# A change to a kernel

A Trainium2 kernel in Tile. Each change is traced through the code before it is run; then its result is given, and at the end why.

## The inputs

The reference program's inputs, by name, type and shape:

~~~text
x: float32 [4, 512, 128]
ctx_1024: float32 [4, 77, 128]
mask_1x1xSxS2_ik1: int32 [1, 1, 512, 77]
mask_BxS2_bf1: bool [4, 77]
L0_attn_W_charge: float32 [1, 128]
L0_attn_b_charge: float32 [1]
L0_attn_W_shell: float32 [64, 128]
L0_attn_b_shell: float32 [64]
L0_attn_omega: float32 [32, 64]
L0_attn_rff_bias: float32 [32]
L0_attn_W_combine: float32 [64, 320]
L0_attn_W_v: float32 [128, 128]
L0_attn_b_v: float32 [128]
L0_attn_W_out: float32 [128, 128]
L0_attn_b_out: float32 [128]
L0_attn_log_temp: float32 []
L0_xattn_w_q: float32 [128, 128]
L0_xattn_w_k: float32 [128, 128]
L0_xattn_w_v: float32 [128, 128]
L0_xattn_w_o: float32 [128, 128]
L0_ffn_W_r: float32 [128, 128]
L0_ffn_W_k: float32 [128, 128]
L0_ffn_W_v: float32 [128, 128]
L0_ffn_mu_r: float32 [128]
L0_ffn_mu_k: float32 [128]
L1_attn_w_qkv: float32 [384, 128]
L1_attn_w_proj: float32 [128, 128]
L1_attn_b_proj: float32 [128]
L1_xattn_W: float32 [128, 256]
L1_xattn_b: float32 [128]
L1_ffn_ln_g: float32 [128]
L1_ffn_ln_b: float32 [128]
L1_ffn_router_w: float32 [128, 8]
L1_ffn_up_W: float32 [8, 128, 512]
L1_ffn_up_b: float32 [8, 512]
L1_ffn_down_W: float32 [8, 512, 128]
L1_ffn_down_b: float32 [8, 128]
L1_ffn_spec0_W: float32 [2, 512, 512]
L1_ffn_spec0_b: float32 [2, 512]
L1_ffn_ln0_g: float32 [2, 512]
L1_ffn_ln0_b: float32 [2, 512]
L1_ffn_spec1a_W: float32 [2, 512, 256]
L1_ffn_spec1a_b: float32 [2, 256]
L1_ffn_spec1b_W: float32 [2, 256, 512]
L1_ffn_spec1b_b: float32 [2, 512]
L1_ffn_ln1_g: float32 [2, 512]
L1_ffn_ln1_b: float32 [2, 512]
L1_ffn_spec2_W: float32 [2, 512, 512]
L1_ffn_spec2_b: float32 [2, 512]
L2_attn_Wq: float32 [128, 128]
L2_attn_bq: float32 [128]
L2_attn_Wk: float32 [128, 128]
L2_attn_bk: float32 [128]
L2_attn_Wv: float32 [128, 128]
L2_attn_bv: float32 [128]
L2_attn_Wo: float32 [128, 128]
L2_attn_bo: float32 [128]
L2_xattn_g_x: float32 [128]
L2_xattn_b_x: float32 [128]
L2_xattn_g_l: float32 [128]
L2_xattn_b_l: float32 [128]
L2_xattn_w_q: float32 [128, 512]
L2_xattn_w_kv: float32 [128, 1024]
L2_xattn_w_out: float32 [512, 128]
L2_xattn_g_o: float32 [128]
L2_xattn_b_o: float32 [128]
L2_ffn_clip_x: float32 [1]
L2_ffn_clip_down: float32 [1]
L2_ffn_w_gate: float32 [352, 128]
L2_ffn_w_up: float32 [352, 128]
L2_ffn_w_down: float32 [128, 352]
L3_attn_w_qkv: float32 [384, 128]
L3_attn_w_proj: float32 [128, 128]
L3_xattn_Wq: float32 [128, 128]
L3_xattn_bq: float32 [128]
L3_xattn_Wk: float32 [128, 128]
L3_xattn_bk: float32 [128]
L3_xattn_Wv: float32 [128, 128]
L3_xattn_bv: float32 [128]
L3_xattn_Wo: float32 [128, 128]
L3_xattn_bo: float32 [128]
L3_ffn_router_w: float32 [8, 128]
L3_ffn_experts_bias: float32 [8]
L3_ffn_w1: float32 [8, 128, 256]
L3_ffn_w3: float32 [8, 128, 256]
L3_ffn_w2: float32 [8, 256, 128]
L3_ffn_sw1: float32 [1, 128, 256]
L3_ffn_sw3: float32 [1, 128, 256]
L3_ffn_sw2: float32 [1, 256, 128]
~~~

## The kernel

This version passes the check below. Parts that the changes do not touch are left out, as marked.

~~~python
import math
from contextlib import ExitStack, contextmanager
import numpy as np
import concourse.bass as bass
import concourse.tile as tile
from concourse import mybir
from concourse.masks import make_identity
F32 = mybir.dt.float32
F32R = mybir.dt.float32r
BF16 = mybir.dt.bfloat16
I32 = mybir.dt.int32
U8 = mybir.dt.uint8
# ... lines 13 to 15 left out
PSUM = bass.MemoryType.PSUM
DRAM = bass.MemoryType.DRAM
B, N, D, L = 4, 512, 128, 77
# ... lines 19 to 21 left out
CAP1 = (512, 256, 256, 1024, 512, 512, 256, 1536)
def T(a):
    return np.ascontiguousarray(np.asarray(a).T)
def layout(i):
    A = {}
# ... lines 27 to 36 left out
        A[name] = np.ascontiguousarray(np.concatenate([np.asarray(p) for p in parts], axis=1))
# ... lines 38 to 49 left out
    wo = np.asarray(i["L2_xattn_w_out"]).reshape(4, 128, D).transpose(1, 0, 2).reshape(128, 4 * D)
    pack("w_x2", [i["L2_xattn_w_q"], i["L2_xattn_w_kv"], wo])
# ... lines 52 to 57 left out
    for k, nm in (("s0", "spec0_W"), ("s1a", "spec1a_W"), ("s1b", "spec1b_W"), ("s2", "spec2_W"), ("dn", "down_W")):
        w = np.asarray(i["L1_ffn_" + nm])
        e, f, g = w.shape
# ... lines 61 to 69 left out
    def col(nm, v):
# ... lines 71 to 76 left out
        names[nm] = (sum(q.shape[1] for q in cols), k)
        cols.append(c.T)
# ... lines 79 to 104 left out
    def row(nm, v):
        v = np.asarray(v).reshape(1, -1)
        rn[nm] = (sum(q.shape[1] for q in rows), v.shape[1])
        rows.append(v)
# ... lines 109 to 127 left out
class K:
    def __init__(self, tc, A, names, rn, ctx):
        self.tc, self.nc, self.A, self.names, self.rn, self.ctx = tc, tc.nc, A, names, rn, ctx
        self.uid = 0
        p = lambda **k: ctx.enter_context(tc.tile_pool(**k))
        self.cp = p(name="const", bufs=1)
        self.sp = p(name="state", bufs=1)
        self.wk, self.mm, self.ne = None, self.mm1, 8
        self.dr = p(name="dr", bufs=1, space=DRAM)
    def nm(self, s="t"):
        self.uid += 1
        return f"{s}_{self.uid}"
# ... lines 140 to 147 stand in the diff
    def st(self, shape, tag, dt=F32, bufs=None):
        kw = {} if bufs is None else {"bufs": bufs}
        return self.sp.tile(list(shape), dt, tag=tag, name=self.nm(tag), **kw)
    def et(self):
        return self.w([128, N], "e", bufs=self.ne)
    def ring(self):
        r = (self.sm, self.sx, self.pa, self.sm, self.ot, self.sx, self.sm, self.mm1)
        self.rpos = getattr(self, "rpos", -1) + 1
        return r[self.rpos % 8]()
    def mm1(self):
        return self.ps.tile([128, 512], F32, tag="mm", name=self.nm("mm"), bufs=self.nb["mm"])
    def pa(self):
        return self.ps.tile([128, 512], F32, tag="pa", name=self.nm("pa"), bufs=self.nb["pa"])
    def sm(self):
        return self.ps.tile([128, 512], F32, tag="sm", name=self.nm("sm"), bufs=self.nb["sm"])
    def sx(self):
        return self.ps.tile([128, 512], F32, tag="sx", name=self.nm("sx"), bufs=self.nb["sx"])
    def ot(self):
        return self.ps.tile([128, 512], F32, tag="ot", name=self.nm("ot"), bufs=self.nb["ot"])
    def dram(self, shape, dt, tag, bufs=1):
        return self.dr.tile(list(shape), dt, tag=tag, name=self.nm(tag), bufs=bufs)
    def col(self, nm, p=128, j=0):
        o, k = self.names[nm]
        return self.cols[:p, o + j : o + j + 1]
    def row(self, nm):
        o, k = self.rn[nm]
        return self.rows[:, o : o + k]
    def rowb(self, nm, t):
        o, k = self.rn[nm]
        return self.rows[:, o : o + k].unsqueeze(1).to_broadcast([128, t, k])
    def setup(self):
        nc, A = self.nc, self.A
# ... lines 180 to 185 left out
        self.cols = self.c(A["cols"].shape)
        nc.sync.dma_start(self.cols, A["cols"])
        self.rows = self.c([128, A["rows"].shape[1]])
        nc.sync.dma_start(self.rows, A["rows"].to_broadcast([128, A["rows"].shape[1]]))
# ... lines 190 to 202 left out
    def load(self, nm, tag=None):
        t = self.t1(self.A[nm].shape)
        self.nc.scalar.dma_start(t, self.A[nm])
        return t
# ... lines 207 to 212 left out
    def norm_stats(self, y, n, w, p=128):
        nc = self.nc
        s6 = self.w([128, 4, 6], "s6", bufs=3)[:p, :n]
        mv = self.w([128, 4, 2], "mv", bufs=3)[:p, :n]
        for t in range(n):
            nc.vector.bn_stats(s6[:, t], y[:, t])
            nc.vector.bn_aggr(mv[:, t], s6[:, t])
# ... lines 220 to 242 left out
    def residual(self, b, p, bias=None, last=False):
# ... lines 244 to 250 left out
        nc.vector.tensor_tensor(y, p.rearrange("p (t d) -> p t d", d=D), x, ALU.add)
        yield
        yield from self.finish(b, y, last)
    def tok_out(self, lhsT, w):
        p = self.mm()
        for t in range(NT):
# ... lines 257 to 262 stand in the diff
            with self.tc.tile_pool(name="p_" + name, bufs=1, space=PSUM, reuse_waits="tile") as q:
# ... lines 264 to 323 stand in the diff
                self.mm = self.mm1
    def l0_attn_prep(self):
        nc, A = self.nc, self.A
        self.wa0 = self.load("w_a0")
        self.om4 = self.load("om4")
        self.wcm = self.t1([128, 3, 64])
# ... lines 330 to 352 left out
    def l0_attn(self):
# ... lines 354 to 356 left out
        def one(b):
# ... lines 358 to 421 left out
            for t in range(NT):
# ... lines 423 to 436 left out
                eT = self.w([128, N], "eT")
                nc.scalar.copy(eT[:, :n], p[:, :n])
                yield
                po = self.mm()
                for c in range(t + 1):
                    nc.tensor.matmul(po[:, :128], v[:, c], eT[:, c * 128 : (c + 1) * 128], start=(c == 0), stop=(c == t))
                nc.scalar.copy(oT[:, t * 128 : n], po[:, :128])
                yield
            yield from self.residual(b, self.tok_out(oT, wa[:, 320:448]), "bo0")
        merge([(one(b), 1) for b in range(B)])
    def stacks(self, nslot, dk):
        nc = self.nc
        nz = 2 if dk == 8 else 1
        self.stk = [(self.t1([128, 8, N], BF16), self.t1([128, 8, nz, N], BF16)) for _ in range(nslot)]
        self.va = [self.t1([128, NT, 128 // dk, 32]) for _ in range(2)]
        one2 = float(np.array([0x3F803F80], np.uint32).view(np.float32)[0])
        for i, (q, k) in enumerate(self.stk):
            if nz == 1:
                nc.vector.memset(k[96:128].bitcast(F32), one2)
            else:
                nc.vector.memset(q[32:64].bitcast(F32), 0.0)
            for z in range(nz if nz == 2 else 0):
                nc.vector.memset(k[64 - 64 * z : 128 - 64 * z, :, z].bitcast(F32), 0.0)
                nc.vector.memset(k[64 * z + 32 : 64 * z + 64, :, z].bitcast(F32), one2)
            if i < 2:
                nc.gpsimd.memset(self.va[i], 0.0)
                nc.gpsimd.memset(self.va[i][:, :, :, dk : dk + 1], 1.0)
        self.nitem = 0
# ... lines 465 to 468 left out
    def stack(self, dst, f, dk, n, tag, rev):
        nc = self.nc
        H = 128 // dk
# ... lines 472 to 478 left out
        sc = self.dram([H, 3, dk, n], BF16, tag + "d", bufs=3)
# ... lines 480 to 490 left out
    def max_rows(self, m, q, dk, parts):
        nc = self.nc
        nz = 2 if dk == 8 else 1
        H = 8 * nz
        mT = self.sm()
        for t in range(NT):
            nc.tensor.transpose(mT[:H, t * 128 : (t + 1) * 128], m[:, t], self.ident)
        rest = mT[:H]
        for i in range(parts):
            c = self.w([16, N], f"mrow{i}", BF16)[:H]
# ... lines 501 to 504 left out
            if i + 1 < parts:
                r = self.w([16, N], f"mrest{i}", bufs=1)[:H]
                nc.vector.tensor_tensor(r, rest, c, ALU.subtract)
                rest = r
    def row_max(self, q, k, nk, parts, mask=None):
# ... lines 510 to 512 left out
        for t in range(NT):
            ts = slice(t * 128, (t + 1) * 128)
            for h0 in range(0, 8, hb):
                hs = min(hb, 8 - h0)
                ps = [self.sm() for _ in range(2)]
                for z in range(2):
                    if mask is not None:
                        nc.tensor.matmul(ps[z][:, : hs * nk], mask[0][:, ts], mask[1][:, : hs * nk], start=True, stop=False)
                for i in range(hs):
                    for z in range(2):
                        nc.tensor.matmul(
                            ps[z][:, i * nk : (i + 1) * nk],
                            q[: 64 * z + 48, h0 + i, ts],
# ... lines 526 to 536 left out
    def weigh(self, o, q, k, nk, parts, va, mask=None):
# ... lines 538 to 540 left out
        for g in range(0, 16, 4):
            ot = self.ot()
            for ci, (c, kn) in enumerate(kcs):
                es = []
                for h in range(g, g + 4):
                    s = self.sx()
# ... lines 547 to 551 left out
                    es.append(e)
# ... lines 553 to 564 left out
    def normalize(self, ot, o, g, dk):
# ... lines 566 to 568 left out
        p = self.transpose4(os.rearrange("p (t k) -> p t k", t=NT), self.pa).rearrange("p (t j k) -> p t j k", t=NT, j=4)
# ... lines 570 to 582 left out
    def values(self, va, lhsT, w, nk, dk, bias=None):
        nc = self.nc
        H = 128 // dk
        p = self.pa()
# ... lines 587 to 591 left out
        pv = p[:kn, : n * 128].rearrange("p (c h d) -> p c h d", c=n, h=H)
# ... lines 593 to 595 left out
        else:
            o_, k_ = self.rn[bias]
            for ci in range(n):
                nc.vector.tensor_tensor(dst[:, ci], pv[:, ci], self.rows[:kn, o_ : o_ + k_].rearrange("p (h d) -> p h d", h=H), ALU.add)
    def l0_xattn(self):
        nc, A = self.nc, self.A
        w = self.load("w_x0")
# ... lines 603 to 607 left out
        ones = self.t1([L, 128])
        nc.vector.memset(ones, 1.0)
        p = self.mm()
        nc.tensor.matmul(p, ones, mf, start=True, stop=True)
        some = self.t1([128, N])
# ... lines 613 to 618 left out
        nc.vector.tensor_scalar(some, some, RT8, None, op0=ALU.mult)
        idr = idr.rearrange("p i k -> p (i k)")
        st = {}
        def a(b):
            q, k, va = st[b] = self.take()
            p = self.pa()
# ... lines 625 to 629 left out
            p = self.pa()
# ... lines 631 to 636 left out
        def m(b):
            q, k, va = st[b]
            self.values(va, self.cT[:, b], w[:, 256:384], L, 8)
            yield from self.row_max(q, k, L, 2, (mb, idr))
        def c(b):
            q, k, va = st[b]
            st[b] = o = self.w([128, NT, 128], "on")
            yield from self.weigh(o, q, k, L, 2, va, mb)
        def d(b):
            p = self.tok_out(self.headsT(st[b]), w[:, 384:512])
            yield
            yield from self.residual(b, p)
        return (a, 3), (m, 9), (c, 8), (d, 4)
    def l0_ffn(self):
        nc = self.nc
        w = self.load("w_f0")
# ... lines 653 to 655 left out
        def c(b):
            xT = self.xT[b]
            xs = []
            for j, n in enumerate(("mur", "muk")):
# ... lines 660 to 662 left out
                xs.append(a)
# ... lines 664 to 679 left out
            yield from self.finish(b, y)
        return None, None, None, (c, 6)
    def l1_attn(self):
        nc = self.nc
        w = self.load("w_a1")
        st = {}
        def a(b):
            q, k, va = st[b] = self.take()
            for dst, o, sc, tag, rev in ((k, 128, 1.0, "k", True), (q, 0, RT8, "q", False)):
                p = self.pa()
# ... lines 690 to 695 left out
        def m(b):
            q, k, va = st[b]
            self.values(va, self.xT[b], w[:, 256:384], N, 8)
            yield from self.row_max(q, k, N, 2)
        def c(b):
            q, k, va = st[b]
            st[b] = o = self.w([128, NT, 128], "on")
            yield from self.weigh(o, q, k, N, 2, va)
        def d(b):
            p = self.tok_out(self.headsT(st[b]), w[:, 384:512])
            yield
            yield from self.residual(b, p, "bp1")
        return (a, 5), (m, 33), (c, 20), (d, 4)
    def l1_xattn(self):
        nc, A = self.nc, self.A
        w = self.load("w_x1")
        bx = self.t1([1, D])
        nc.scalar.dma_start(bx, A["b1x"])
        one = self.t1([1, 128])
        nc.vector.memset(one, 1.0)
# ... lines 716 to 724 left out
        def c(b):
            p = self.mm()
            for t in range(NT):
                ts = slice(t * 128, (t + 1) * 128)
                nc.tensor.matmul(p[:, ts], self.xT[b][:, ts], w[:, 0:128], start=True, stop=False)
                nc.tensor.matmul(p[:, ts], one, cb[:, b], start=False, stop=True)
            yield from self.residual(b, p)
        return None, None, None, (c, 4)
    def route_init(self):
        nc = self.nc
        self.rt = self.c(self.A["w_rt"].shape)
# ... lines 736 to 752 left out
        for c in range(v.shape[0]):
# ... lines 754 to 803 left out
    def after(self, i, j, sync=True):
# ... lines 805 to 809 left out
    def scatter(self, rows, ix, key, done):
        nc = self.nc
        for t in range(NT):
            for a in range(2):
# ... lines 814 to 822 left out
                done.append(i)
# ... lines 824 to 833 left out
    def l1_route(self):
        nc = self.nc
        self.w1, self.p1, self.sc1 = [None] * B, [None] * B, []
        def d(b):
# ... lines 838 to 853 left out
            self.p1[b] = self.places(b, sel)
            yield
            self.scatter(z, self.p1[b], "s1", self.sc1)
            yield
        return None, None, None, (d, 5)
    def weights1(self, e):
        nc, A = self.nc, self.A
        kd, a = e % 4, e // 4
        W = {"up": self.w([128, 512], "wup"), "dn": self.w([128, 4, D], "wdn"), "db": self.w([128, D], "wdb")}
        nc.sync.dma_start(W["up"], A["m_up"][e])
        if kd < 3:
            W["sp"] = self.w([128, 4, 512], "wsp")
            if kd == 1:
                W["sa"] = self.w([128, 4, 256], "wsa", bufs=1)
                nc.sync.dma_start(W["sa"], A["m_s1a"][a])
                nc.sync.dma_start(W["sp"][:, :2], A["m_s1b"][a])
            else:
                nc.sync.dma_start(W["sp"], A[f"m_s{kd}"][a])
        if kd < 2:
            W["sb"] = self.w([128, 512], "wsb")
            nc.sync.dma_start(W["sb"], A["s0b" if kd == 0 else "s1bb"][a : a + 1].to_broadcast([128, 512]))
        nc.sync.dma_start(W["dn"], A["m_dn"][e])
        nc.sync.dma_start(W["db"], A["dnb"][e : e + 1].to_broadcast([128, D]))
        return W
    def expert1(self, e, W, rows, n, done=()):
# ... lines 879 to 892 left out
        for f in range(4):
            p = self.mm()
            nc.tensor.matmul(p[:, :n], W["up"][:, f * 128 : (f + 1) * 128], xT, start=True, stop=True)
            t = self.w([128, N], f"h1_{f}")[:, :n]
            nc.scalar.activation(t, p[:, :n], AF.Gelu, bias=self.col("upb", 128, e * 4 + f))
            h.append(t)
            yield
        if kd in (1, 2):
            h2 = []
            for g in range(4 if kd == 2 else 2):
                p = self.mm()
                for f in range(4):
                    nc.tensor.matmul(p[:, :n], W["sp" if kd == 2 else "sa"][:, f, g * 128 : (g + 1) * 128], h[f], start=f == 0, stop=f == 3)
# ... lines 906 to 908 left out
                h2.append(t)
                yield
            h = h2
        if kd < 2:
            y = self.w([128, NT, 512], "y1")
            s6 = self.w([128, 4, 6], "s6", bufs=3)
            mv = self.w([128, 4, 2], "mv", bufs=3)
            for t in range(tn):
                p = self.mm()
                for f in range(len(h)):
                    nc.tensor.matmul(p, h[f][:, t * 128 : (t + 1) * 128], W["sp"][:, f], start=f == 0, stop=f == len(h) - 1)
                nc.vector.tensor_tensor(y[:, t], p, W["sb"], ALU.add)
                nc.vector.bn_stats(s6[:, t], y[:, t])
                nc.vector.bn_aggr(mv[:, t], s6[:, t])
# ... lines 923 to 928 left out
            for g in range(4):
# ... lines 930 to 936 left out
                h2.append(t)
# ... lines 938 to 940 left out
        for t in range(tn):
            for g in range(4):
                nc.tensor.matmul(p[:, t * 128 : (t + 1) * 128], h[g][:, t * 128 : (t + 1) * 128], W["dn"][:, g], start=g == 0, stop=g == 3)
        o = self.w([128, NT, D], "eo")[:, :tn]
        nc.vector.tensor_tensor(
            o, p[:, :n].rearrange("p (t d) -> p t d", t=tn), W["db"].unsqueeze(1).to_broadcast([128, tn, D]), ALU.add
        )
        nc.sync.dma_start(rows, o)
        yield
    def rows_of(self, e, o, n):
# ... lines 951 to 973 stand in the diff
            nc.vector.memset(lim[:, e : e + 1], float(CAP1[e]))
        ov = self.t1([1, 8])
        nc.vector.tensor_tensor(ov, cnt, lim, ALU.subtract)
        st = self.t1([1, 16], I32)
        nc.gpsimd.iota(st, pattern=[[128, 16]], base=0, channel_multiplier=0)
        sf = self.t1([1, 16])
# ... lines 980 to 986 left out
        nc.vector.tensor_reduce(mx, ov, AX.X, ALU.max)
        nc.vector.tensor_copy(oi[:, 8:9], mx)
        some = nc.values_load(oi[:, 8:9], min_val=0, max_val=16)
        with tc.If(some > 0):
            for e in range(8):
                We = self.weights1(e)
# ... lines 993 to 1000 stand in the diff
        w = self.w1[b]
        y = self.w([128, NT, D], "y")
        for t in range(NT):
            nc.vector.scalar_tensor_tensor(y[:, t], g[:, t, 0], w[:, t, 0:1], self.xk[b][:, t], op0=ALU.mult, op1=ALU.add)
            nc.vector.scalar_tensor_tensor(y[:, t], g[:, t, 1], w[:, t, 1:2], y[:, t], op0=ALU.mult, op1=ALU.add)
# ... lines 1006 to 1012 stand in the diff
        ebd = [self.t1([128, 4, NT, 128]) for _ in range(2)]
        for e in ebd:
            nc.gpsimd.memset(e, 0.0)
        bq = self.t1([128, 1])
# ... lines 1017 to 1022 stand in the diff
                nc.tensor.matmul(p, w[:, o : o + 128], self.xT[b], start=True, stop=True)
                f = self.w([128, N], "f")
                nc.scalar.activation(f, p, AF.Identity, bias=bias, scale=sc)
                yield
                self.stack(dst, f, dk, N, tag, rev)
                yield
        def m(b):
            q, k, va = st[b]
            self.values(va, self.xT[b], w[:, 256:384], N, dk, "bv2")
            m = self.w([128, NT, H], "nmax2")
            for h0 in range(0, H, 2):
                p = self.sm().rearrange("p (i t k) -> p i t k", i=2, t=NT)
# ... lines 1035 to 1045 left out
        def c(b):
            q, k, va = st[b]
            st[b] = o = self.w([128, NT, 128], "on")
            for g in (0, 4):
                e = ebd[g // 4]
                for j0 in (0, 2):
                    s = self.sx().rearrange("p (i t k) -> p i t k", i=2, t=NT)
# ... lines 1053 to 1077 left out
                            start=True,
                            stop=True,
                            tile_position=(0, 32 * j),
                        )
                self.normalize(ot, o, g, dk)
                yield
        def d(b):
# ... lines 1085 to 1101 stand in the diff
        r = self.rstd(mv[:, :, 1], B, p=L)
        for b in range(B):
            nc.vector.tensor_scalar(ck[:, b], ck[:, b], mv[:, b, 0:1], r[:, b : b + 1], op0=ALU.subtract, op1=ALU.mult)
# ... lines 1105 to 1111 stand in the diff
        )
        mk = self.t1([1, B * L], U8)
        nc.scalar.dma_start(mk, A["cmask"])
# ... lines 1115 to 1131 stand in the diff
            t = (self.t1([128, 2, N], F32R), self.t1([65, 2, N], F32R), self.t1([128, 2, NP], F32R), self.t1([65, 2, NP], F32R))
            sl.append(t)
            f1 = self.w([128, 2 * NP], "f1", bufs=1)
            nc.vector.memset(f1[64:65], 1.0)
            nc.vector.tensor_copy(t[3][64:65].rearrange("p h n -> p (h n)"), f1[64:65])
        kvs, vs, outs, sums = {}, {}, {}, {}
        def a(j):
            b, i = j // 4, j % 4
            if i == 0:
# ... lines 1141 to 1146 left out
                p = self.transpose4(z, self.pa)
                kv = self.w([128, NP], "kv", bufs=1)
                nc.scalar.activation(kv[:, :N], p, AF.Identity, bias=self.col("bl"), scale=self.col("gl"))
                nc.gpsimd.tensor_copy(kv[:, N:], cn[:, b])
                kvs[b] = kh, kl = self.w([128, NP], "kvh", F32R), self.w([128, NP], "kvl", F32R)
                self.split_r(kh, kl, kv, nc.vector)
# ... lines 1153 to 1155 left out
            three = ((wh, kh), (wl, kh), (wh, kl))
# ... lines 1157 to 1159 left out
            p = self.pa()
# ... lines 1161 to 1170 left out
            for c in (slice(0, N), slice(N, NP)):
                n = c.stop - c.start
                p = self.pa()
# ... lines 1174 to 1184 left out
            if i == 0:
                v = vs[b] = self.w([128, 5, 512], "v2")
                for c in range(5):
                    kn = 128 if c < 4 else L + 1
                    p = self.pa()
# ... lines 1190 to 1194 left out
        def m(j):
# ... lines 1196 to 1198 left out
            for hh in range(2):
                for t in range(NT):
                    ts = slice(t * 128, (t + 1) * 128)
                    p = self.sm()
                    nc.tensor.matmul(p, Q1[:, hh, ts], K1[:, hh, :N], start=True, stop=True)
                    nc.vector.tensor_reduce(m[:, 0, hh, t : t + 1], p, AX.X, ALU.max, negate=True)
                    yield
                p = self.sm()[:, : NT * (L + 1)].rearrange("p (t k) -> p t k", t=NT)
                for t in range(NT):
                    ts = slice(t * 128, (t + 1) * 128)
                    nc.tensor.matmul(p[:, t], Q1[:, hh, ts], K1[:, hh, N:], start=True, stop=False)
                    nc.tensor.matmul(p[:, t], one, mrow[:, b], start=False, stop=True)
# ... lines 1211 to 1213 left out
            mT = self.sm()
# ... lines 1215 to 1219 left out
        def c(j):
# ... lines 1221 to 1225 left out
            def scores(c):
# ... lines 1227 to 1229 left out
                for hh in range(2):
                    s = self.sx()
# ... lines 1232 to 1236 left out
                    else:
                        nc.scalar.activation(e[:kn], s[:kn], AF.Exp, bias=mcol[:, b : b + 1])
                    ee.append(e)
# ... lines 1240 to 1265 left out
            outs[j] = oT
            sums[j] = es
            yield
        def d(j):
            b, i = j // 4, j % 4
            es, oT = sums[j], outs[j]
            p = self.mm()
            for hh in range(2):
                for t in range(NT):
                    nc.tensor.matmul(p[:, hh * NT + t : hh * NT + t + 1], es[:, hh, t * 128 : (t + 1) * 128], ones[:, 0:1], start=True, stop=True)
# ... lines 1276 to 1280 left out
            p = self.transpose4(rx.rearrange("p t j d -> p t (j d)"))
            nc.vector.tensor_tensor(oT, p, oT, ALU.mult)
            yield
            if i < 3:
                return
            p = self.mm()
# ... lines 1287 to 1293 stand in the diff
            xb = self.w([128, NT, D], "xb")
            nc.gpsimd.tensor_tensor(xb, self.xk[b], self.rowb("bo", NT), ALU.add)
            yield
            y = self.w([128, NT, D], "y")
            for t in range(NT):
                nc.vector.tensor_scalar(y[:, t], pv[:, t], mv[:, t, 0:1], r[:, t : t + 1], op0=ALU.subtract, op1=ALU.mult)
# ... lines 1300 to 1302 left out
            yield from self.finish(b, y)
        return (a, 12), (m, 22), (c, 11), (d, 8), 4 * B
    def max_all(self, m, n):
# ... lines 1306 to 1310 left out
        one = self.w([1, 128], "mxone")
        nc.vector.memset(one, 1.0)
        p = self.mm()
        nc.tensor.matmul(p[:, 0:1], one, r, start=True, stop=True)
# ... lines 1315 to 1322 left out
    def quant_w(self, w, n):
        nc = self.nc
        k = w.shape[1]
# ... lines 1326 to 1329 left out
        q = self.w([128, 352], "wq", BF16)[:n, :k]
# ... lines 1331 to 1345 left out
    def l2_ffn(self):
        nc, A = self.nc, self.A
# ... lines 1348 to 1351 left out
        pb = lambda: self.ps.tile([128, 1024], BF16, tag="mm", name=self.nm("mmb"), bufs=1)[:, :512]
        for nm in ("w_fg", "w_fu"):
            wT[nm] = self.t1([128, 352], BF16)
            p = pb()
            for j, (o, n) in enumerate(parts):
                wl = self.w([128, 352], "wl")
                nc.sync.dma_start(wl[:n, :128], A[nm][o : o + n])
                q, wsc[nm, j] = self.quant_w(wl[:n, :128], n)
                nc.tensor.transpose(p[:, o : o + n], q, self.identb[:n, :n])
            nc.scalar.copy(wT[nm], p[:, :352])
        wl = self.w([128, 352], "wl")
        nc.sync.dma_start(wl, A["w_fd"])
        q, dsc = self.quant_w(wl, 128)
# ... lines 1365 to 1385 left out
        hh = [self.t1([128, 3, N]) for _ in range(B)]
# ... lines 1387 to 1404 left out
        merge([(up(b), 1) for b in range(B)])
# ... lines 1406 to 1408 left out
        def down(b):
# ... lines 1410 to 1415 left out
            for t in range(NT):
                ts = slice(t * 128, (t + 1) * 128)
                for j, (o, n) in enumerate(parts):
                    nc.tensor.matmul(p[:, ts], hq[:n, j, ts], wdT[:n, j], start=j == 0, stop=j == 2)
# ... lines 1420 to 1423 left out
            yield from self.finish(b, y)
        merge([(down(b), 1 + 0.001 * b) for b in range(B)])
    def l3_attn(self):
        nc, tc = self.nc, self.tc
        w = self.load("w_a3")
        H, dk = 16, 8
        ones = self.t1([128, 128])
        nc.vector.memset(ones, 1.0)
        ext = self.t1([128, 2, H])
        nc.vector.memset(ext[:, 0], -1e30)
        nc.vector.memset(ext[:, 1], 1e30)
        self.q3, self.k3 = (self.dram([B, H, dk, N], F32, t) for t in ("gq", "gk"))
# ... lines 1436 to 1438 left out
        def a(b):
            q, k, va = st[b] = self.take()
            for dst, dd, o, sc, tag, rev in ((k, self.k3, 128, 1.0, "k", True), (q, self.q3, 0, RT8, "q", False)):
                p = self.pa()
# ... lines 1443 to 1449 left out
        def m(b):
# ... lines 1451 to 1453 left out
            nc.gpsimd.tensor_copy(vt.rearrange("p t (h d) -> p t h d", h=H), va[:, :, :, :dk])
            nc.sync.dma_start(self.v3[b], vt)
            p = self.pa()
            for c in range(NT):
                nc.tensor.matmul(p[:, :128], ones, vt[:, c], start=c == 0, stop=c == NT - 1)
# ... lines 1459 to 1462 left out
            for t in range(NT):
                n = (t + 1) * 128
                ts = slice(t * 128, n)
                hb = N // n
                for h0 in range(0, 8, hb):
                    hs = min(hb, 8 - h0)
                    ps = [self.sm()[:, : hs * n].rearrange("p (h n) -> p h n", h=hs) for _ in range(2)]
                    for i in range(hs):
                        for z in range(2):
                            nc.tensor.matmul(
                                ps[z][:, i], q[: 64 * z + 48, h0 + i, ts], k[: 64 * z + 48, h0 + i, z, :n], start=True, stop=False
# ... lines 1474 to 1484 left out
        def c(b):
# ... lines 1486 to 1488 left out
            for g in range(0, H, 4):
                ot = self.ot()
                for c in range(NT):
                    c0 = c * 128
                    es = []
                    for h in range(g, g + 4):
                        s = self.sx()
# ... lines 1496 to 1499 left out
                        es.append(e)
# ... lines 1501 to 1512 left out
                p = self.transpose4(os.rearrange("p (t k) -> p t k", t=NT), self.pa).rearrange("p (t j k) -> p t j k", t=NT, j=4)
# ... lines 1514 to 1531 left out
        run_items([((a, 4), (m, 30), (c, 20), None)])
# ... lines 1533 to 1538 left out
        nc.tensor.matmul(p[:1, 0:1], e2[:, 0:1], ones[:, 0:1], start=True, stop=True)
# ... lines 1540 to 1544 left out
        def d(b):
            p = self.tok_out(self.headsT(self.o3[b]), w[:, 384:512])
            yield
            yield from self.residual(b, p)
        return d, 4
    def clipped_attn(self):
        nc, tc = self.nc, self.tc
        H, dk = 16, 8
        for b in range(B):
            od = self.dram([H, 128, NT, dk], F32, "go")
            v = self.et().rearrange("p (t d) -> p t d", t=NT)
            nc.sync.dma_start(v, self.v3[b])
            vd = self.dram([H, 128, NT, dk], F32, "gvh")
            for t in range(NT):
                nc.sync.dma_start(vd[:, :, t].rearrange("h p d -> p h d"), v[:, t].rearrange("p (h d) -> p h d", h=H))
            with tc.For_i(0, H, 1) as i:
                q, k = self.et()[:dk], self.et()[:dk]
                v, o = self.w([128, NT, dk], "cv", bufs=1), self.w([128, NT, dk], "co", bufs=1)
                one = lambda d: d[bass.ds(i, 1)].rearrange("o a ... -> (o a) ...")
                nc.sync.dma_start(q, one(self.q3[b]))
                nc.sync.dma_start(k, one(self.k3[b]))
                nc.sync.dma_start(v, one(vd))
# ... lines 1567 to 1588 left out
                nc.sync.dma_start(one(od), o)
            for t in range(NT):
                nc.sync.dma_start(self.o3[b][:, t].rearrange("p (h d) -> p h d", h=H), od[:, :, t].rearrange("h p d -> p h d"))
    def l3_xattn(self, pre=None):
        nc = self.nc
        w = self.load("w_x3")
        bq = self.t1([128, 1])
        nc.vector.tensor_scalar(bq, self.col("bq3"), RT8, None, op0=ALU.mult)
        st = {}
        def a(b):
            q, k, va = st[b] = self.take()
            p = self.pa()
            nc.tensor.matmul(p[:, :L], w[:, 128:256], self.cT[:, b], start=True, stop=True)
            f = self.w([128, N], "f")
            nc.scalar.activation(f[:, :L], p[:, :L], AF.Identity, bias=self.col("bk3"))
            self.stack(k, f[:, :L], 8, L, "k77", True)
            yield
            if pre:
                yield from pre[0](b)
            p = self.pa()
            nc.tensor.matmul(p, w[:, 0:128], self.xT[b], start=True, stop=True)
            f = self.w([128, N], "f")
            nc.scalar.activation(f, p, AF.Identity, bias=bq, scale=RT8)
            yield
            self.stack(q, f, 8, N, "q", False)
            yield
        def m(b):
            q, k, va = st[b]
            self.values(va, self.cT[:, b], w[:, 256:384], L, 8, "bv3")
            yield from self.row_max(q, k, L, 2)
        def c(b):
            q, k, va = st[b]
            st[b] = o = self.w([128, NT, 128], "on")
            yield from self.weigh(o, q, k, L, 2, va)
        def d(b):
            p = self.tok_out(self.headsT(st[b]), w[:, 384:512])
            yield
            yield from self.residual(b, p, "bo3")
        return (a, 7 if pre else 3), (m, 9), (c, 8), (d, 4)
    def l3_route(self):
        nc = self.nc
        self.w3, self.p3, self.sc3 = [None] * B, [None] * B, []
        sw = self.load("e_sw")
        def d(b):
            p = self.mm()
            for t in range(NT):
                nc.tensor.matmul(p[:, t * 8 : t * 8 + 8], self.xT[b][:, t * 128 : (t + 1) * 128], self.rt[:, 8:], start=True, stop=True)
            sel, self.w3[b] = self.top2(p[:, : NT * 8].rearrange("p (t e) -> p t e", t=NT), "eb")
            yield
            self.p3[b] = self.places(b, sel)
            yield
            self.scatter(self.xk[b], self.p3[b], "s3", self.sc3)
            yield
            p = yield from self.expert3(sw, self.xT[b], N)
            y = self.xk[b]
            nc.vector.tensor_tensor(y, p.rearrange("p (t d) -> p t d", t=NT), y, ALU.add)
            yield
        return None, None, None, (d, 8)
    def expert3(self, w, xT, n, bufs=2):
        nc = self.nc
        h = []
        for f in range(2):
# ... lines 1651 to 1660 left out
            h.append(t)
# ... lines 1662 to 1669 left out
    def l3_experts(self):
        nc, tc = self.nc, self.tc
        BK = 256
        NB = 2 * B * N // BK + 7
# ... lines 1674 to 1686 left out
        ji = self.t1([1, NB], I32)
        nc.gpsimd.iota(ji, pattern=[[1, NB]], base=0, channel_multiplier=0)
        jf = self.t1([1, NB])
        nc.vector.tensor_copy(jf, ji)
        ge = self.t1([1, NB, 8])
        nc.vector.tensor_tensor(ge, jf.unsqueeze(2).to_broadcast([1, NB, 8]), st.unsqueeze(1).to_broadcast([1, NB, 8]), ALU.is_ge)
        ex = self.t1([1, NB])
# ... lines 1694 to 1696 left out
        g2 = self.t1([1, NB, 7])
        nc.vector.tensor_tensor(g2, ge[:, :, :7], step[:, :7].unsqueeze(1).to_broadcast([1, NB, 7]), ALU.mult)
        ro = self.t1([1, NB])
        nc.vector.tensor_reduce(ro, g2, AX.X, ALU.add)
        nc.vector.scalar_tensor_tensor(ro, jf, float(BK), ro, op0=ALU.mult, op1=ALU.add)
        tab = self.t1([1, 2, NB], I32)
# ... lines 1703 to 1706 left out
        def one(j):
            e = nc.values_load(tab[:, 0, j : j + 1], engines=SP, min_val=0, max_val=7)
            r = nc.values_load(tab[:, 1, j : j + 1], engines=SP, min_val=0, max_val=8 * B * N + 6 * BK)
            w = self.w([128, 768], "w3e", bufs=4)
            nc.sync.dma_start(w, self.A["e_w"][bass.ds(e, 1)].rearrange("o p c -> (o p) c"))
            x = self.w([128, 2, D], "x3", bufs=4)
            rows = self.xr[bass.ds(r, BK)].rearrange("(p t) d -> p t d", p=128)
            i = nc.sync.dma_start(x, rows)
            for k in self.sc3:
                self.after(i, k)
            self.free(i, "b3")
            yield
            p = self.mm()
            for t in range(2):
                nc.tensor.transpose(p[:, t * 128 : (t + 1) * 128], x[:, t], self.ident)
            xT = self.w([128, BK], "x3T", bufs=4)
            nc.scalar.copy(xT, p[:, :BK])
            yield
            p = yield from self.expert3(w, xT, BK, 4)
            o = self.w([128, 2, D], "o3", bufs=4)
            nc.vector.tensor_copy(o, p[:, :BK].rearrange("p (t d) -> p t d", t=2))
            i = nc.sync.dma_start(rows, o)
            self.free(i, "b3")
            self.st3.append(i)
            yield
        live, n = [], 0
        while n < NB or live:
            while n < NB and len(live) < 3:
                live.append(one(n))
                n += 1
            for g in list(live):
                try:
                    next(g)
                except StopIteration:
                    live.remove(g)
        for b in range(B):
            g = self.gather(self.p3[b], self.st3)
            w, y = self.w3[b], self.xk[b]
            for t in range(NT):
                for a in range(2):
                    nc.vector.scalar_tensor_tensor(y[:, t], g[:, t, a], w[:, t, a : a + 1], y[:, t], op0=ALU.mult, op1=ALU.add)
            for _ in self.finish(b, y, True):
                pass
LAYERS = ["l0_attn", "l0_xattn", "l0_ffn", "l1_attn", "l1_xattn", "l1_ffn", "l2_attn", "l2_xattn", "l2_ffn", "l3_attn", "l3_xattn", "l3_ffn"]
def merge(gs):
    gs = [[g, n, 0] for g, n in gs]
    while gs:
        e = min(gs, key=lambda e: (e[2] + 1) / e[1])
        e[2] += 1
        try:
            next(e[0])
        except StopIteration:
            gs.remove(e)
def chain(*gs):
    for g in gs:
        yield from g
def run_items(layers, ahead=True):
    items = []
    for fs in layers:
        for b in range(fs[4] if len(fs) > 4 else B):
            if fs[0] is None and len(items) >= B:
                items[b - B][3].append((fs[3], b))
            else:
                items.append([[(f, b)] if f else [] for f in fs[:4]])
    n = len(items)
    for k in range(-2, n + 1):
        gs = []
        for s in range(4):
            if 0 <= k + 2 - s < n and items[k + 2 - s][s]:
                fs = items[k + 2 - s][s]
                gs.append((chain(*[f[0](b) for f, b in fs]), sum(f[1] for f, _ in fs)))
                if s == 0 and ahead:
                    merge(gs)
                    gs = []
        merge(gs)
def build(tc, A, names, rn, layers=LAYERS):
    with ExitStack() as ctx:
        k = K(tc, A, names, rn, ctx)
        k.setup()
        k.run(layers)
        if layers[-1] != LAYERS[-1]:
            for b in range(B):
                tc.nc.sync.dma_start(A["out"].rearrange("(b t p) d -> b p t d", b=B, p=128)[b], k.xk[b])
def kernel(**inputs):
    import concourse.bacc as bacc
    from concourse.bass_utils import run_bass_kernel_spmd
    arrays, names, rn = layout(inputs)
    nc = bacc.Bacc("TRN2", target_bir_lowering=False, num_devices=1)
    A = {n: nc.dram_tensor("in_" + n, a.shape, mybir.dt.from_np(a.dtype), kind="ExternalInput").ap() for n, a in arrays.items()}
# ... lines 1796 to 1798 left out
    r = run_bass_kernel_spmd(nc, [{"in_" + n: a for n, a in arrays.items()}], core_ids=[0])
    return np.asarray(r.results[0]["out"]).reshape(B, N, D)
~~~

## The check

Each version is built for the chip and then run in the instruction-level simulator with its race detector on. The run must end, and the outputs must be finite and agree with the reference within bounds. A version can fail by a data race, a semaphore race, a deadlock, NaN or inf, wrong values, a read of memory that it has not written, or a refusal by the build. The simulator fills memory that was never written with NaN and refuses most reads of bytes that still belong to an earlier tile. Tile gives a tile its slot at its first write; tiles of one tag take their slots in the order in which the code first writes them, while other ready work may be reordered; a deadlock over slots is found when the kernel is built. The race detector takes semaphore waits and drains, with what follows from them, as order. Queue order serves between TensorE's matmuls and transposes, except in the row-tile case below; on another engine it does not order a compute instruction's write after an earlier compute instruction's read, whatever the distance. It also counts as data races, when nothing orders them, two engines on one PSUM bank and 32-partition quadrant, reads included; two matmuls from different row tiles of one tiling mode into one bank and quadrant; and two Pool instructions in which different Q7 cores both read or both write the same 16 partitions, the cores being counted from each operand's start partition. A wait on an engine's compute instruction covers its earlier compute instructions. Most reads of SBUF or PSUM bytes last written under another tensor's name are refused, padding included.

## Change 1, to the kernel above

~~~diff
--- before.py
+++ after.py
@@ -140,8 +140,8 @@
     def c(self, shape, dt=F32, tag=None):
         tag = tag or self.nm("c")
         return self.cp.tile(list(shape), dt, tag=tag, name=self.nm(tag))
-    def t1(self, shape, dt=F32):
-        return self.wk.tile(list(shape), dt, tag=self.nm("t1"), name=self.nm("t1"), bufs=1)
+    def t1(self, shape, dt=F32, pool=None):
+        return (pool or self.wk).tile(list(shape), dt, tag=self.nm("t1"), name=self.nm("t1"), bufs=1)
     def w(self, shape, tag, dt=F32, bufs=None):
         kw = {} if bufs is None else {"bufs": bufs}
         return self.wk.tile(list(shape), dt, tag=tag, name=self.nm(tag), **kw)
@@ -257,6 +257,11 @@
             self.nc.tensor.matmul(p[:, t * 128 : (t + 1) * 128], lhsT[:, t * 128 : (t + 1) * 128], w, start=True, stop=True)
         return p
     @contextmanager
+    def outer(self, name):
+        with self.tc.tile_pool(name="o_" + name, bufs=1, reuse_waits="tile") as p:
+            self.wk = p
+            yield p
+    @contextmanager
     def phase(self, name, bufs=2, pa=1, sm=3, sx=2, ot=1, mm=1):
         self.nb = dict(pa=pa, sm=sm, sx=sx, ot=ot, mm=mm)
         with self.tc.tile_pool(name="w_" + name, bufs=bufs, reuse_waits="tile") as p:
@@ -264,60 +269,65 @@
                 self.wk, self.ps = p, q
                 yield
     def run(self, layers):
-        ls = [n for n in layers if n in ("l0_attn",)]
-        if ls:
-            with self.phase("p0", B):
-                self.mm = self.ring
-                self.l0_attn()
-                self.mm = self.mm1
-        ls = [n for n in layers if n in ("l0_xattn", "l0_ffn", "l1_attn", "l1_xattn")]
-        if "l1_ffn" in layers or "l3_ffn" in layers:
+        has = lambda *n: any(k in layers for k in n)
+        if has("l1_ffn", "l3_ffn"):
             self.route_init()
-        if "l1_ffn" in layers:
-            ls.append("l1_route")
-        if ls:
-            with self.phase("p1"):
-                if "l0_xattn" in ls or "l1_attn" in ls:
-                    self.stacks(3, 8)
-                run_items([getattr(self, n)() for n in ls])
-        if "l1_ffn" in layers:
+        with self.outer("s1"):
+            if has("l0_xattn", "l1_attn"):
+                self.stacks(3, 8)
+            if has("l0_attn"):
+                with self.phase("p0"):
+                    self.mm = self.ring
+                    self.l0_attn()
+                    self.mm = self.mm1
+            ls = [n for n in layers if n in ("l0_xattn", "l0_ffn", "l1_attn", "l1_xattn")]
+            if has("l1_ffn"):
+                ls.append("l1_route")
+            if ls:
+                with self.phase("p1"):
+                    run_items([getattr(self, n)() for n in ls])
+        if has("l1_ffn"):
             with self.phase("p2"):
                 self.mm = self.ring
                 self.l1_experts()
                 self.mm = self.mm1
-        if "l1_ffn" in layers or "l2_attn" in layers:
-            with self.phase("p3"):
-                if "l2_attn" in layers:
-                    self.stacks(3, 16)
-                if "l1_ffn" in layers:
-                    merge([(chain(*[self.l1_combine(b) for b in range(B)]), 1)])
-                if "l2_attn" in layers:
-                    run_items([self.l2_attn()])
-        if "l2_xattn" in layers:
-            with self.phase("p4", pa=2, sm=2, sx=2):
-                run_items([self.l2_xattn()], False)
-        if "l2_ffn" in layers:
-            with self.phase("p5"):
-                self.mm = self.ring
-                self.l2_ffn()
-                self.mm = self.mm1
-        ls = [n for n in layers if n in ("l3_attn", "l3_xattn", "l3_ffn")]
-        if ls:
-            with self.phase("p6"):
-                self.ne = 6
-                if ls != ["l3_ffn"]:
-                    self.stacks(3, 8)
-                pre = self.l3_attn() if "l3_attn" in ls else None
-                items = []
-                if "l3_xattn" in ls:
-                    items.append(self.l3_xattn(pre))
-                elif pre:
-                    items.append((None, None, None, pre))
-                if "l3_ffn" in ls:
-                    items.append(self.l3_route())
-                if items:
-                    run_items(items)
-        if "l3_ffn" in ls:
+        with self.outer("x2") as x2:
+            if has("l2_xattn"):
+                with self.phase("p3a"):
+                    self.l2_xattn_prep(x2)
+            if has("l1_ffn", "l2_attn"):
+                with self.phase("p3"):
+                    pre = self.l1_combine if has("l1_ffn") else None
+                    if has("l2_attn"):
+                        self.stacks(3, 16)
+                        run_items([self.l2_attn(pre)])
+                    else:
+                        run_items([(None, None, None, (pre, 1))])
+            if has("l2_xattn"):
+                with self.phase("p4", pa=2, sm=2, sx=2):
+                    run_items([self.l2_xattn()], False)
+        with self.outer("s6"):
+            if has("l3_attn", "l3_xattn"):
+                self.stacks(3, 8)
+            if has("l2_ffn"):
+                with self.phase("p5"):
+                    self.mm = self.ring
+                    self.l2_ffn()
+                    self.mm = self.mm1
+            if has("l3_attn", "l3_xattn", "l3_ffn"):
+                with self.phase("p6"):
+                    self.ne = 6
+                    pre = self.l3_attn() if has("l3_attn") else None
+                    items = []
+                    if has("l3_xattn"):
+                        items.append(self.l3_xattn(pre))
+                    elif pre:
+                        items.append((None, None, None, pre))
+                    if has("l3_ffn"):
+                        items.append(self.l3_route())
+                    if items:
+                        run_items(items)
+        if has("l3_ffn"):
             with self.phase("p7"):
                 self.mm = self.ring
                 self.l3_experts()
@@ -951,23 +961,6 @@
         return self.xr[e * B * N + o : e * B * N + o + n].rearrange("(p t) d -> p t d", p=128)
     def l1_experts(self):
         nc, tc = self.nc, self.tc
-        gens = []
-        W = {}
-        def one(e, o, n):
-            if o == 0:
-                W[e] = self.weights1(e)
-            yield
-            yield from self.expert1(e, W[e], self.rows_of(e, o, n), n, self.sc1)
-        blocks = [(e, o, min(512, CAP1[e] - o)) for e in (3, 0, 1, 2, 7, 4, 5, 6) for o in range(0, CAP1[e], 512)]
-        live = []
-        while blocks or live:
-            while blocks and len(live) < 2:
-                live.append(one(*blocks.pop(0)))
-            for g in list(live):
-                try:
-                    next(g)
-                except StopIteration:
-                    live.remove(g)
         cnt = self.run8[:1, B]
         lim = self.t1([1, 8])
         for e in range(8):
@@ -993,8 +986,24 @@
                 n = nc.values_load(oi[:, e : e + 1], min_val=0, max_val=(B * N - CAP1[e]) // 128)
                 with tc.For_i(0, n, 1) as i:
                     r = self.xr[bass.ds(e * B * N + CAP1[e] + i * 128, 128)].rearrange("(p t) d -> p t d", p=128)
-                    for _ in self.expert1(e, We, r, 128):
+                    for _ in self.expert1(e, We, r, 128, self.sc1):
                         pass
+        W = {}
+        def one(e, o, n):
+            if o == 0:
+                W[e] = self.weights1(e)
+            yield
+            yield from self.expert1(e, W[e], self.rows_of(e, o, n), n, self.sc1)
+        blocks = [(e, o, min(512, CAP1[e] - o)) for e in (3, 0, 1, 2, 7, 4, 5, 6) for o in range(0, CAP1[e], 512)]
+        live = []
+        while blocks or live:
+            while blocks and len(live) < 2:
+                live.append(one(*blocks.pop(0)))
+            for g in list(live):
+                try:
+                    next(g)
+                except StopIteration:
+                    live.remove(g)
     def l1_combine(self, b):
         nc = self.nc
         g = self.gather(self.p1[b])
@@ -1006,7 +1015,7 @@
         nc.gpsimd.tensor_tensor(y, y, self.xk[b], ALU.add)
         yield
         yield from self.finish(b, y)
-    def l2_attn(self):
+    def l2_attn(self, pre=None):
         nc = self.nc
         w = self.load("w_a2")
         H, dk, R = 8, 16, 96
@@ -1017,6 +1026,8 @@
         nc.vector.tensor_scalar(bq, self.col("bq2"), 0.25, None, op0=ALU.mult)
         st = {}
         def a(b):
+            if pre:
+                yield from pre(b)
             q, k, va = st[b] = self.take()
             for dst, o, sc, bias, tag, rev in ((k, 128, 1.0, self.col("bk2"), "k", True), (q, 0, 0.25, bq, "q", False)):
                 p = self.pa()
@@ -1085,17 +1096,19 @@
             p = self.tok_out(self.headsT(st[b]), w[:, 384:512])
             yield
             yield from self.residual(b, p, "bo2")
-        return (a, 4), (m, 5), (c, 6), (d, 4)
+        return (a, 8), (m, 5), (c, 6), (d, 4)
     def split_r(self, hi, lo, src, eng=None):
         self.nc.scalar.copy(hi, src)
         (eng or self.nc.gpsimd).tensor_tensor(lo, src, hi.bitcast(F32), ALU.subtract)
-    def l2_xattn(self):
+    def l2_xattn_prep(self, pool):
         nc, A = self.nc, self.A
-        w = self.load("w_x2")
-        H, NK, NP = 8, N + L, N + L + 1
-        wh, wl = self.t1([128, 3, 512], F32R), self.t1([128, 3, 512], F32R)
+        wq = self.t1([128, 1536])
+        nc.scalar.dma_start(wq, A["w_x2"][:, :1536])
+        wo = self.t1([128, 4, D], F32, pool)
+        nc.scalar.dma_start(wo, A["w_x2"][:, 1536:].rearrange("p (n d) -> p n d", n=4))
+        wh, wl = self.t1([128, 3, 512], F32R, pool), self.t1([128, 3, 512], F32R, pool)
         for i in range(3):
-            self.split_r(wh[:, i], wl[:, i], w[:, i * 512 : (i + 1) * 512])
+            self.split_r(wh[:, i], wl[:, i], wq[:, i * 512 : (i + 1) * 512])
         ck = self.t1([L, B, D])
         nc.scalar.dma_start(ck, A["ck"])
         mv = self.norm_stats(ck, B, D, L)
@@ -1105,7 +1118,7 @@
         p = self.mm()
         for b in range(B):
             nc.tensor.transpose(p[:, b * L : (b + 1) * L], ck[:, b], self.ident[:L, :L])
-        cn = self.t1([128, B, L + 1])
+        cn = self.t1([128, B, L + 1], F32, pool)
         nc.vector.memset(cn[:, :, L:], 0.0)
         nc.vector.tensor_scalar(
             cn[:, :, :L], p[:, : B * L].rearrange("p (b l) -> p b l", b=B), self.col("gx"), self.col("bx"), op0=ALU.mult, op1=ALU.add
@@ -1115,17 +1128,22 @@
         mf = self.t1([1, B, L + 1])
         nc.vector.memset(mf, 0.0)
         nc.vector.tensor_copy(mf[:, :, :L], mk.rearrange("p (b l) -> p b l", b=B))
-        mrow = self.t1([1, B, L + 1], BF16)
+        mrow = self.t1([1, B, L + 1], BF16, pool)
         nc.vector.tensor_scalar(mrow, mf, 0.0, -1e30, op0=ALU.is_equal, op1=ALU.mult)
         mkT = self.t1([L, B], U8)
         nc.scalar.dma_start(mkT, A["cmaskT"])
-        mcol = self.t1([L, B])
+        mcol = self.t1([L, B], F32, pool)
         nc.vector.tensor_copy(mcol, mkT)
         nc.vector.tensor_scalar(mcol, mcol, 0.0, -1e30, op0=ALU.is_equal, op1=ALU.mult)
-        one = self.t1([1, 128], BF16)
+        one = self.t1([1, 128], BF16, pool)
         nc.vector.memset(one, 1.0)
-        ones = self.t1([128, 64])
+        ones = self.t1([128, 64], F32, pool)
         nc.vector.memset(ones, 1.0)
+        self.x2 = (wh, wl, wo, cn, mrow, mcol, one, ones)
+    def l2_xattn(self):
+        nc, A = self.nc, self.A
+        H, NP = 8, N + L + 1
+        wh, wl, wo, cn, mrow, mcol, one, ones = self.x2
         NS = 3
         sl = []
         for _ in range(NS):
@@ -1287,7 +1305,7 @@
             for t in range(NT):
                 ts = slice(t * 128, (t + 1) * 128)
                 for n in range(4):
-                    nc.tensor.matmul(p[:, ts], outs[4 * b + n][:, ts], w[:, 1536 + n * 128 : 1664 + n * 128], start=n == 0, stop=n == 3)
+                    nc.tensor.matmul(p[:, ts], outs[4 * b + n][:, ts], wo[:, n], start=n == 0, stop=n == 3)
             pv = p.rearrange("p (t d) -> p t d", t=NT)
             mv = self.norm_stats(pv, NT, D)
             r = self.rstd(mv[:, :, 1], NT)
~~~

### Trace

1. The diff, hunk by hunk.
 - `t1` gains `pool=None`; the tag stays unique, with `bufs=1`.
 - `outer` opens an SBUF pool and sets `self.wk` to it.
 - `run`: `stacks(3, 8)` moves into `outer("s1")` ahead of p0, and into `outer("s6")` ahead of p5. `phase("p0", B)` becomes `phase("p0")`, so the default `bufs` drops from 4 to 2. `route_init` moves ahead of p0. `l2_xattn_prep(x2)` runs in its own phase p3a. `l1_combine` becomes `pre` of `l2_attn`.
 - `l1_experts`: the overflow `tc.If` moves ahead of the main blocks, and its `expert1` call receives `self.sc1`.
 - `l2_attn.a` runs `pre(b)` first; its merge weight goes from 4 to 8.
 - `l2_xattn` is split: `w_x2` is loaded as `wq` and `wo`; eight tiles go to pool x2 and travel through `self.x2`.
 - The output projection reads `wo[:, n]`.

2. Pool selection. `outer("s1")` sets `self.wk = p`, and `self.stacks(3, 8)` follows before any phase, so `t1` allocates in s1. `phase` then executes `self.wk, self.ps = p, q`. On leaving a phase `wk` still names a closed pool, but every later user first enters a phase or an outer. In "s6" the `stacks` call comes directly after `outer`. In "x2" the prep runs inside p3a and passes `pool` explicitly for tiles that survive. No write goes to a closed pool.

3. Stack contents and `take`. Do two stack sets overwrite each other's `self.stk`? The order is s1 (used in p1), p3's `stacks(3, 16)` (used in p3), then s6 (used in p6). Each call resets `self.stk`, `self.va` and `self.nitem`, and no phase between a set's creation and its use takes another set. l2_ffn in p5 shows no `take`. Closed.

4. Size of the moved stacks: q is 8*512*2 = 8 KiB and k is 8*2*512*2 = 16 KiB, so three slots make 72 KiB. `va` is 4*16*32*4 = 8 KiB twice, 16 KiB. The total is 88 KiB per partition, now resident under p0 and p5. The Trainium skill gives about 208 KiB usable per partition. The rest of p0 and p5 is largely left out, so the sum cannot be formed. The space also explains the cut of p0's depth.

5. p0 with default depth 2. l0_attn ends with `merge([(one(b), 1) for b in range(B)])`. The key `(e[2] + 1) / e[1]` has equal weights, so the order is round robin: a step of b=0, then 1, 2, 3, then b=0 again. Four generators are therefore live at once, while `w` without `bufs` now has two slots per tag.
 - `eT = self.w([128, N], "eT")` takes the default. First-write order: eT(0,t0), eT(1,t0), eT(2,t0), eT(3,t0), eT(0,t1), and so on, 16 tiles in all.
 - Is `eT` alone a cycle? eT(2,t0) needs eT(0,t0) or eT(1,t0) released, by the matmuls into po(0,t0) or po(1,t0). Those come later in the code but read only their own batch's data, and other ready work may move ahead. The PSUM ring has eight entries: sm three times, sx twice, pa, ot and mm once each, equal to `nb`. At this stage it holds p(0..3) and po(0..3), eight distinct banks. po(0,t0) can start while p(2) still holds its bank. So `eT` alone does not deadlock.

6. Tiles that live across the t loop. `nc.scalar.copy(oT[:, t * 128 : n], po[:, :128])` writes one `oT` per batch at each t, and `tok_out(oT, ...)` reads it after the last t. `v[:, c]` is read at every t for c up to t. Both live through the whole loop, one per batch, four batches in parallel. Their allocations are in the omitted lines of `one`; whether they take the default depth, the `et()` depth of 8 or `t1` is not visible.
 - Suppose one such tile, X, takes the default. X(0) and X(1) hold both slots. X(2) needs X(0) or X(1) released, at the end of that batch's loop for `oT`, or at its last `po` matmul for `v`.
 - If X is `v`, batch 2 cannot compute po(2,t0), so its eT tile is never released. If X is `oT`, po(2,t0) cannot be evacuated.
 - Follow `v`: eT(2,t0) and eT(3,t0) may be written once batches 0 and 1 release their t0 tiles. They then occupy both eT slots, read only by matmuls needing v(2) and v(3). eT(0,t1) is the next eT and needs one of those slots. v(0) is released only after batch 0's t=3, which needs eT(0,t1). The cycle is v(2) -> v(0) -> eT(0,t1) -> eT(2,t0) -> v(2), and v(1) needs eT(1,t1), which stands behind eT(0,t1).
 - Follow `oT`: po(2,t0) holds a PSUM bank that only the copy into oT(2) frees. The ring returns to that bank eight allocations later, for a later t, and its tag's first writes go in order. Batch 0 then needs tiles that stand behind those of batches 2 and 3 in the order of first writes, before it reaches t=3 and releases oT(0). The wait closes again, by way of PSUM.
 The earlier version had exactly B=4 slots per default tag, one per batch, so no such wait existed.

7. l1_experts order. Do overflow loads read rows before the scatter has landed? Formerly `expert1(e, We, r, 128)` had no `done` list but followed the main blocks. Now `self.sc1` is passed, as in the main blocks. The lines using `done` are left out, as is `after`. Overflow rows start at `e*B*N + CAP1[e]`, main rows end there, so the two are disjoint. The final store `nc.sync.dma_start(rows, o)` feeds `gather(self.p1[b])`, whose ordering lines are also left out; no printed line drops a dependency of that store. No fault is established.

8. Combine in front of l2_attn. `run_items` with `ahead` merges stage 0 alone, so `l1_combine(b)` and its `finish` for batch b precede `take`, the projections from `self.xT[b]`, and the later `d(b)`. `d(k-1)` touches another batch's state. Each batch combines once, two rounds ahead of its c stage. Closed.

9. l2_xattn split. `w_x2` packs 512 + 1024 + 512 columns. `wq` takes 0..1535 and `wo` takes 1536..2047, so `wo[:, n]` is the former slice `1536 + n*128`. `wh`, `wl`, `cn`, `mrow`, `mcol`, `one` and `ones` are written in p3a under the same tile objects p4 reads. `ck`, `mf` and `mk` stay in p3a and are not read later. The tuple unpacks in the order it was packed. The pool stays open through p4. The x2 growth is about 12 + 2 KiB plus small tiles; p3's full sum cannot be formed. The GPSIMD operands of `split_r` are SBUF, legal by the skill's rule that GPSIMD cannot reach PSUM.

10. Weighing. The expert reorder, the combine and the split close as far as printed lines go. The new sharp point is p0: four round-robin batches, a repeatedly allocated `eT` with two slots, and per-batch `oT` and `v` spanning the loop. If either uses default depth, the slot wait is circular on every schedule and is found at build. The hidden allocations could escape it through explicit depths, and the unseen space totals are a smaller risk. The forecast is a deadlock over p0's slots.

Verdict before the run: it deadlocks (chance of passing: 30 in 100).

### Result

The version deadlocked.

~~~text
DeadlockException: Deadlock detected!
Tile xb_250_780 (needed by I-781, InstTensorTensor from kernel.py::248) is waiting for a slot of tag 'xb' of pool 'w_p0' (bufs=2); all of that tag's slots are held by xb_244_762, xb_247_771.
Tile run8_4773_17187 (needed by I-17188, InstMemset from kernel.py::799) is waiting for a slot of tag 'run8' of pool 'state' (bufs=1); all of that tag's slots are held by run8_1264_4104.
Tile v0_104_336 (needed by I-337, InstTensorTensor from kernel.py::397) is waiting for a slot of tag 'v0' of pool 'w_p0' (bufs=2); all of that tag's slots are held by v0_100_322, v0_102_329.
Tile mm_141_442 (needed by I-443, InstMatmult from kernel.py::424) is waiting for a slot of tag 'mm' of pool 'p_p0' (bufs=1); all of that tag's slots are held by mm_105_338.
Tile ph_140_439 (needed by I-440, InstTensorTensor from kernel.py::429) is waiting for a slot of tag 'ph' of pool 'w_p0' (bufs=2); all of that tag's slots are held by ph_136_425, ph_138_432.
If the tiles on a line above must be live at the same time, raise bufs= for their tag or give some of them another tag.
  line 1815, in kernel: with tile.TileContext(nc, schedule_with_timeline_sim=True) as tc:
~~~

## Trying a fix

Step 6 found this: v0_104 waits for two `v0` slots held by v0_100 and v0_102. `ph` and `xb` repeat it with bufs=2; mm_141 and run8_4773 likely queue behind. `merge` must keep only two batches live, since depth B would undo the cut.

~~~diff
--- before.py
+++ after.py
@@ -454,5 +454,6 @@
                 yield
             yield from self.residual(b, self.tok_out(oT, wa[:, 320:448]), "bo0")
-        merge([(one(b), 1) for b in range(B)])
+        for b0 in range(0, B, 2):
+            merge([(one(b), 1) for b in range(b0, b0 + 2)])
     def stacks(self, nslot, dk):
         nc = self.nc
~~~

Two live generators share two slots per default tag, the same one slot per batch as the passing version; batch 2 first writes its tiles after all code of batches 0 and 1. The eight-bank ring serves fewer batches. No space is added. The left-out lines could keep three tiles of one tag live inside a step, and later phases, above all the moved overflow `tc.If` with `self.sc1`, may hold a fault that this deadlock hid. Chance of passing: 75 in 100.

The patched version passed the check.

The run confirms that two live batches fit depth 2, and that the kept hunks, 88 KiB of stacks included, pass together; none was tested alone, and the version was not run on a chip. The patch cures the fault and gives up interleaving batches 2 and 3 with 0 and 1 in the order of the code. "`merge` must keep only two batches live" is too strong: the message itself also names more `bufs` for single tags, which was not tried, and whether the space allows it cannot be read from the printed lines. The message does not show whether `mm_141` only queues behind the wait or is a part of it: its slot is held by `mm_105`, whose number follows directly on that of `v0_104`.

## Why change 1 failed

The deciding rule is the stated one: a tile takes its slot at its first write, and tiles of one tag are first written in code order. A third batch's tile therefore stands in the queue ahead of every later tile of its tag, those that batches 0 and 1 still need included. Before the change, `phase("p0", B)` gave each of the four batches its own slot in every tag of default depth. Which tag or bank closes the wait rests on left-out lines.

On a chip. The build stops while the instructions are being ordered, so no program exists and nothing reaches a chip.

The trace in hindsight. The forecast was right. Step 6 decided it, by counting "exactly B=4 slots per default tag, one per batch". It asked whether `v` takes the default depth; the message shows 'v0' with bufs=2, likely that tile. Its closing links through `eT` and through `oT` rested on left-out lines, and the message lists neither tag. Step 4 left the space total open; the patched version keeps the 88 KiB of stacks and passed, so space was not a second fault.

To carry over. When a change lowers a pool's default `bufs`, count the generators that stay interleaved over its tags: if more are live than there are slots for tiles held across yields, ask whether the release of a held slot needs a tile or bank that stands behind the waiting generator's. If it does, limit the number started at once or give those tags more slots.
